# A change to a kernel

A Trainium2 kernel in raw Bass. Each change is traced through the code before it is run; then its result is given, and at the end why.

## The inputs

From the reference program:

~~~python
kernel_name = 'mk_macaron_d1_jaxref_r8_d97eaf'
_drawn_inputs = setup_inputs
def setup_inputs(seed: int=0):
    np.random.seed(seed)
    _w = jnp.asarray
    def _L0_attn_setup():
        import jax, jax.numpy as jnp
        import numpy as np
        HIDDEN = 128
        TILE = 128
        key = jax.random.key(seed)
        ks = jax.random.split(key, 9)
        B, S, D = (2, 512, HIDDEN)
        s = 1.0 / np.sqrt(D)
        return {'batch': jax.random.normal(ks[0], (B, S, D), jnp.float32), 'Wq': jax.random.normal(ks[1], (D, D), jnp.float32) * s, 'bq': jax.random.normal(ks[2], (D,), jnp.float32) * 0.01, 'Wk': jax.random.normal(ks[3], (D, D), jnp.float32) * s, 'bk': jax.random.normal(ks[4], (D,), jnp.float32) * 0.01, 'Wv': jax.random.normal(ks[5], (D, D), jnp.float32) * s, 'bv': jax.random.normal(ks[6], (D,), jnp.float32) * 0.01, 'Wo': jax.random.normal(ks[7], (D, D), jnp.float32) * s, 'bo': jax.random.normal(ks[8], (D,), jnp.float32) * 0.01}
    _L0_attn_in = _L0_attn_setup()
    def _L0_ffn_setup():
        import jax, jax.numpy as jnp
        import numpy as np
        TOP_K = 2
        E = 8
        D = 128
        F = 256
        B, S = (2, 128)
        key = jax.random.key(seed)
        ks = jax.random.split(key, 8)
        sc = 0.02
        return {'x_bsD': jax.random.normal(ks[0], (B, S, D), dtype=jnp.float32), 'router_DE': jax.random.normal(ks[1], (D, E), dtype=jnp.float32) * sc, 'w_in_shared_FD': jax.random.normal(ks[2], (F, D), dtype=jnp.float32) * sc, 'w_out_shared_DF': jax.random.normal(ks[3], (D, F), dtype=jnp.float32) * sc, 'w_swiglu_FD': jax.random.normal(ks[4], (F, D), dtype=jnp.float32) * sc, 'w_in_eDF': jax.random.normal(ks[5], (E, D, F), dtype=jnp.float32) * sc, 'w_swiglu_eDF': jax.random.normal(ks[6], (E, D, F), dtype=jnp.float32) * sc, 'w_out_eFD': jax.random.normal(ks[7], (E, F, D), dtype=jnp.float32) * sc}
    _L0_ffn_in = _L0_ffn_setup()
    _d = {'L0_attn_batch': _L0_attn_in['batch'], 'L0_attn_Wq': _L0_attn_in['Wq'], 'L0_attn_bq': _L0_attn_in['bq'], 'L0_attn_Wk': _L0_attn_in['Wk'], 'L0_attn_bk': _L0_attn_in['bk'], 'L0_attn_Wv': _L0_attn_in['Wv'], 'L0_attn_bv': _L0_attn_in['bv'], 'L0_attn_Wo': _L0_attn_in['Wo'], 'L0_attn_bo': _L0_attn_in['bo'], 'L0_ffn_router_DE': _L0_ffn_in['router_DE'], 'L0_ffn_w_in_shared_FD': _L0_ffn_in['w_in_shared_FD'], 'L0_ffn_w_out_shared_DF': _L0_ffn_in['w_out_shared_DF'], 'L0_ffn_w_swiglu_FD': _L0_ffn_in['w_swiglu_FD'], 'L0_ffn_w_in_eDF': _L0_ffn_in['w_in_eDF'], 'L0_ffn_w_swiglu_eDF': _L0_ffn_in['w_swiglu_eDF'], 'L0_ffn_w_out_eFD': _L0_ffn_in['w_out_eFD']}
    _x0 = _d['L0_attn_batch']
    _d['L0_attn_batch'] = jax.random.normal(jax.random.fold_in(jax.random.key(seed), 1), (16, 512, 128), dtype=_x0.dtype)
    del _x0
    return _d
def setup_inputs(seed=0):
    import zlib
    import numpy as np
    out = dict(_drawn_inputs(seed))
    spreads = {}
    factors = {'L0_attn_bq': 8.0,
     'L0_attn_bk': 8.0,
     'L0_attn_bv': 5.242,
     'L0_attn_bo': 5.433,
     'L0_ffn_router_DE': 8.0,
     'L0_ffn_w_in_shared_FD': 6.836,
     'L0_ffn_w_out_shared_DF': 6.76,
     'L0_ffn_w_swiglu_FD': 6.826,
     'L0_ffn_w_in_eDF': 8.0,
     'L0_ffn_w_swiglu_eDF': 8.0,
     'L0_ffn_w_out_eFD': 8.0}
    for name, (base, spread) in spreads.items():
        noise = np.random.default_rng([zlib.crc32(name.encode()), seed]).standard_normal(out[name].shape)
        drawn = base * np.exp(spread * noise) if base else spread * noise
        out[name] = jnp.asarray(drawn.astype(out[name].dtype))
    for name, factor in factors.items():
        out[name] = (out[name] * factor).astype(out[name].dtype)
    return out
~~~

## The kernel

This version passes the check below. Parts that the changes do not touch are left out, as marked.

~~~python
from contextlib import ExitStack
import concourse.bass as bass
from concourse import mybir
F32 = mybir.dt.float32
F32R = mybir.dt.float32r
BF16 = mybir.dt.bfloat16
I32 = mybir.dt.int32
U32 = mybir.dt.uint32
ACT = mybir.ActivationFunctionType
ALU = mybir.AluOpType
AXX = mybir.AxisListType.X
P = 128
BT = 4
TOPK = 2
# ... lines 15 to 17 left out
    def __init__(self, eng, sem, n=0):
        self.eng, self.sem, self.n = eng, sem, n
    def did(self, ins):
        ins.then_inc(self.sem, 1)
        self.n += 1
        return ins
    def mark(self):
        return self.sem, self.n
    def settle(self):
        self.eng.wait_ge(self.sem, self.n)
def macaron(nc, batch, wq, bq, wk, bk, wv, bv, wo, bo, router, w_in_sh, w_out_sh, w_sw_sh,
            w_in_e, w_sw_e, w_out_e, out):
    B, S, D = batch.shape
    E, _, F = w_in_e.shape
    N = B * S
    T = N // P
    NB = T // BT
    W = BT * P
# ... lines 36 to 38 left out
    CAP = N + 2 * P
    SLOTS = 8
    XB = 10
    NT = TOPK * T // 2 + E - 1
# ... lines 43 to 51 stand in the diff
    ROW = D + 2
    PADS = TOPK * N
    SCALE = float(D) ** -0.5
    SENT = BT * TOPK * 16
    RB = 4
# ... lines 57 to 63 stand in the diff
    FIRST_OF = {lo: g for g, (lo, hi) in enumerate(GROUPS)}
    x_t = batch.rearrange("b (j p) d -> p (b j) d", p=P)
    out_t = out.rearrange("b (j p) d -> p (b j) d", p=P)
    pairs = nc.dram_tensor("pairs", [E * CAP + DUMMY * 2 * P, ROW], F32).ap()
    results = nc.dram_tensor("results", [PADS + (E + DUMMY) * 2 * P, D], F32).ap()
    results_t = results[0:PADS, :].rearrange("(k t p) d -> p k t d", k=TOPK, p=P)
    with ExitStack() as ctx:
        def sb(name, shape, dt=F32, mem=ctx):
            return mem.enter_context(nc.sbuf_tensor(name, shape, dt))
        def sem(name):
            return ctx.enter_context(nc.semaphore(name))
# ... lines 75 to 77 left out
        X = sb("X", [P, T, D])
# ... lines 79 to 89 left out
        ident = sb("ident", [P, P])
        before = sb("before", [P, P], BF16)
# ... lines 92 to 98 stand in the diff
        eps_c = sb("eps_c", [P, 1])
# ... lines 100 to 120 stand in the diff
        TNH = sb("TNH", [P, 2, BT, TOPK])
        HOT = sb("HOT", [P, BT, TOPK, E])
# ... lines 123 to 139 left out
        y_loaded = sems("y_loaded", 2)
        yf_loaded = sems("yf_loaded", YBUFS)
# ... lines 142 to 144 left out
        y_sent = sems("y_sent", XB)
        stored = sems("stored", 2)
# ... lines 147 to 153 left out
        def x_block(b):
            return X[:, BT * b:BT * b + BT, :]
# ... lines 156 to 159 left out
        block = ctx.enter_context(nc.Block())
# ... lines 161 to 181 left out
        def dve_top(dve, st, n):
# ... lines 183 to 185 left out
            for j in range(BT):
                ins = dve.max(TOP[:, n % 2, j, :], SC[:, j, :])
            ins.then_inc(k["topped"], 1)
        def dve_pick(dve, st, n):
            dve.wait_ge(k["topped"], n + 1)
            for j in range(BT):
                ins = dve.max_index(TOPI[:, j, :], TOP[:, n % 2, j, :], SC[:, j, :])
# ... lines 193 to 201 left out
            st.did(dve.tensor_tensor(CUMB[:, :, :], HOTB[:, 1:BT + 1, :], HOTB[:, 0:BT, :], ALU.add))
            st.settle()
            dve.tensor_tensor(CUMB[:, 2:BT, :], CUMB[:, 2:BT, :], CUMB[:, 0:BT - 2, :], ALU.add).then_inc(k["picked"], 1)
# ... lines 205 to 213 stand in the diff
            st.settle()
            with nc.allow_low_precision(reason="row numbers: whole, below 2^24"):
                dve.tensor_reduce(POS[:, buf, :, :], PICK[:, :, :, :], AXX, ALU.add).then_inc(k["placed"], 1)
        def pool_scatter(pool, n, buf, pay, sent):
# ... lines 218 to 220 left out
            for j in range(BT):
                for c in range(TOPK):
                    pool.indirect_dma_start(pairs, bass.IndirectOffsetOnAxis(ap=POS[:, buf, j, c:c + 1], axis=0),
# ... lines 224 to 285 stand in the diff
            st.did(dve.tensor_tensor(packed[:, :, :], to[0:1, 3 * P:3 * P + NTAB].rearrange("a (r u) -> a r u", u=SLOTS),
                                     places[:, :].unsqueeze(1).to_broadcast([1, NW, SLOTS]), ALU.mult))
            st.did(dve.tensor_copy(row_of[:, :], to[0:1, 2 * P:2 * P + NTAB]))
# ... lines 289 to 297 stand in the diff
            pads = [sp.alloc_register(f"pad{ffn}_{e}") for e in range(E)]
            sp.reg_load(pads, pad_at[0:1, :])
# ... lines 300 to 302 left out
            sp.wait_ge(k["padded"], 16 * E * (ffn + 1))
        with ExitStack() as mem:
            PAY = sb("PAY1", [P, RB, TOPK, BT, ROW], mem=mem)
# ... lines 306 to 319 left out
            ST = sb("ST1", [P, T, 6], mem=mem)
            MV = sb("MV1", [P, T, 2], mem=mem)
# ... lines 322 to 324 left out
            def _(sp):
                for g in range(2):
                    lo, hi = GROUPS[g]
                    sp.dma_start(X[:, BT * lo:BT * hi, :], x_t[:, BT * lo:BT * hi, :]).then_inc(x_loaded[g], 16)
                small = k["small_loaded"]
                sp.dma_start(wst[:, 0:2, :], w_in_sh.rearrange("(c p) d -> p c d", p=P)).then_inc(small, 16)
                sp.dma_start(wst[:, 2:4, :], w_sw_sh.rearrange("(c p) d -> p c d", p=P)).then_inc(small, 16)
                sp.dma_start(wst[:, 4:6, :].rearrange("p c d -> p (c d)"), w_out_sh).then_inc(small, 16)
                for n, w in enumerate((wq, wk, wv, wo)):
                    sp.dma_start(wqo[:, n, :], w).then_inc(small, 16)
                for g in range(2, len(GROUPS)):
                    lo, hi = GROUPS[g]
                    sp.dma_start(X[:, BT * lo:BT * hi, :], x_t[:, BT * lo:BT * hi, :]).then_inc(x_loaded[g], 16)
                sp.wait_ge(k["consts"], 1)
                sp.dma_start(pairs[E * CAP:E * CAP + DUMMY * 2 * P, :].rearrange("(e p) r -> p e r", p=P),
                             pad_rows[:, :, :]).then_inc(k["pads_written"], 16)
                st3 = stage[:, :].rearrange("p (e g f) -> p e g f", e=E, g=2)
                sp.dma_start(st3[:, :, 0, :], w_in_e.rearrange("e d f -> d e f")).then_inc(k["weights_loaded"], 16)
                sp.dma_start(st3[:, :, 1, :], w_sw_e.rearrange("e d f -> d e f")).then_inc(k["weights_loaded"], 16)
                sp.dma_start(WOE[:, :].rearrange("p (e c d) -> p e c d", e=E, c=FC),
                             w_out_e.rearrange("e (c p) d -> p e c d", p=P)).then_inc(k["weights_loaded"], 16)
                sp.wait_ge(k["weights_loaded"], 48)
                sp_pad(sp, 0)
            @block.gpsimd
            def _(pool):
                st = Steps(pool, pool_s)
                for m, v in ((ident, 0.0), (before, 1.0), (ones, 1.0), (HOTB, 0.0), (eps_c, EPS)):
                    ins = pool.memset(m[tuple(slice(None) for _ in m.shape)], v)
# ... lines 353 to 356 left out
                st.did(pool.affine_select(out=ident[:, :], in_=ident[:, :], compare_op=ALU.not_equal, fill=1.0,
                                          base=0, pattern=[[-1, P]], channel_multiplier=1))
                st.did(pool.affine_select(out=before[:, :], in_=before[:, :], compare_op=ALU.is_gt, fill=0.0,
                                          base=0, pattern=[[1, P]], channel_multiplier=-1))
                st.did(pool.iota(ints[:, E:2 * E], pattern=[[1, E]], base=0, channel_multiplier=0))
                st.did(pool.iota(ints[:, 0:E], pattern=[[CAP, E]], base=0, channel_multiplier=0))
                st.did(pool.iota(dest[:, :, :], pattern=[[N, TOPK], [P, T]], base=0, channel_multiplier=1))
# ... lines 364 to 370 stand in the diff
                st.did(pool.iota(ints[:, :], pattern=[[P, 2 * E]], base=PADS + 2 * E * P, channel_multiplier=1))
# ... lines 372 to 388 stand in the diff
                    if j == 0:
                        pool.wait_ge(k["normed"], b + 1)
                    pool.tensor_copy(PAY[:, b % RB, 1, j, 0:D], PAY[:, b % RB, 0, j, 0:D]).then_inc(k["pay1"], 1)
                def scatter(n, c):
                    b, j = n // BT, n % BT
                    if j == 0 and c == 0:
                        pool.wait_ge(k["gated"], b + 1)
                        pool.wait_ge(k["placed"], b + 1)
                    if c == 1:
                        pool.wait_ge(k["pay1"], n + 1)
                    pool.indirect_dma_start(
                        pairs, bass.IndirectOffsetOnAxis(ap=POS[:, b % RB, j, c:c + 1], axis=0),
                        PAY[:, b % RB, c, j, :], None).then_inc(scattered1[b % RB], 16)
# ... lines 402 to 466 left out
            def _(dve):
# ... lines 468 to 556 left out
                for i in range(-2, NB + 3):
# ... lines 558 to 573 left out
                    if 0 <= i + 1 < NB:
                        low(i + 1)
                        gate(i + 1)
# ... lines 577 to 583 stand in the diff
                        shared_weights()
# ... lines 585 to 595 left out
            def _(pe):
# ... lines 597 to 701 left out
        def dve_shared_step(dve, i, lo, hi, KH, KL, SSG, HID):
            if lo <= i + 2 < hi:
                b = i + 2
                dve.wait_ge(k["xt_high"], NB - WOVEN + b + 1)
                dve.tensor_tensor(KL[:, b % 2, :], XTR[:, W * b:W * (b + 1)], KH[:, b % 2, :].bitcast(F32),
                                  ALU.subtract).then_inc(k["kept_split"], 1)
            if lo <= i + 1 < hi:
                b = i + 1
                for c in range(FC):
                    dve.wait_ge(k[f"silu{c}"], NB - WOVEN + b + 1)
                    dve.tensor_tensor(HID[:, b % 2, c * W:(c + 1) * W], bank[3 + 2 * c][:, :], SSG[:, c, :], ALU.mult)\
# ... lines 713 to 721 stand in the diff
                mem = ctx if ffn else own
                XS = sb(f"XS{ffn}", [P, XB, 2, ROW], mem=mem)
# ... lines 724 to 730 left out
                halves = 2 * WOVEN if ffn else 0
# ... lines 732 to 734 left out
                tile_at, half_at = [], []
# ... lines 736 to 744 left out
                def half_of(n):
                    return EARLY + half_at.index(n) // 2, half_at.index(n) % 2
# ... lines 747 to 757 stand in the diff
                    return (done + i) // XB
                class Numbers:
# ... lines 760 to 769 left out
                    def ahead(self, i):
# ... lines 771 to 773 left out
                    def expert(self, i):
                        return self.eng.snap(self.numbers[i % 4], min_val=0, max_val=E - 1)
                @block.vector
                def _(dve):
# ... lines 778 to 790 left out
                    def low(n):
                        dve.wait_ge(k["xs_high"], past + n + 1)
                        x = half_x(n) if is_half(n) else bank[tile_at[n] % 2][:, 0:2 * P]
                        dve.tensor_tensor(XSL[:, n % 2, :], x, XSH[:, n % 2, :].bitcast(F32),
                                          ALU.subtract).then_inc(k["xs_low"], 1)
# ... lines 796 to 801 stand in the diff
                           .then_inc(k["half_added"], 1)
                    no.ahead(0)
                    dve.wait_ge(xs_loaded[slot(0)], 16 * (turns(0) + 1))
                    weights(0)
# ... lines 806 to 815 stand in the diff
                            low(i + 2)
# ... lines 817 to 824 left out
                def _(pool):
                    for i in range(NT):
                        u = slot(i)
                        pool.wait_ge(k["e_out"], done + i + 1)
                        for j in range(2):
# ... lines 830 to 840 stand in the diff
                    sp.wait_ge(k["table_done"], ffn + 1)
                    for r in range(NW):
                        sp.reg_load(rows, row_of[0:1, r * SLOTS:(r + 1) * SLOTS])
                        if r == 0:
                            sp.wait_ge(k["shared_added"], NB + EARLY if ffn else NB)
                            sent = scattered2 if ffn else scattered1
                            for n, s in enumerate(sent):
                                sp.wait_ge(s, SENT * len(range(n, NB, len(sent))))
                        for u in range(min(SLOTS, NT - r * SLOTS)):
                            row = sp.snap(rows[u], min_val=0, max_val=E * CAP + (DUMMY - 1) * 2 * P)
                            i = r * SLOTS + u
                            if turns(i):
# ... lines 853 to 870 stand in the diff
                        if j == 0:
                            act.wait_ge(xs_loaded[slot(i)], 16 * (turns(i) + 1))
                        act.activation(XG[:, i % 2, j, :], XS[:, slot(i), j, 0:D], ACT.Copy,
                                       scale=XS[:, slot(i), j, AT_GATE:AT_GATE + 1]).then_inc(k["xs_scaled"], 1)
                    def high(n):
                        if is_half(n):
                            b, h = half_of(n)
                            act.wait_ge(k["xt_copied"], NB * ffn + b + 1)
# ... lines 879 to 958 left out
                            down(i - 1)
# ... lines 960 to 988 stand in the diff
            PAY = sb("PAY2", [P, AB, TOPK, BT, ROW], mem=mem)
            KH = sb("KHa", [P, EARLY, W], F32R, mem=mem)
            KL = sb("KLa", [P, EARLY, W], F32R, mem=mem)
            AN = sb("AN", [P, 2, BT, D], mem=mem)
# ... lines 993 to 996 left out
            PR = sb("PR", [P, 2, BT, W], mem=mem)
# ... lines 998 to 1004 left out
            LA = sb("LA", [P, BT], mem=mem)
            RA = sb("RA", [P, 4, BT], mem=mem)
            NA = sb("NA", [P, 4, BT], mem=mem)
            SR = sb("SR", [P, BT, 6], mem=mem)
            MR = sb("MR", [P, 4, BT, 2], mem=mem)
# ... lines 1010 to 1014 left out
            HID = Y2[:, :, :, :, :].rearrange("p b c j d -> p b (c j d)")
            @block.sync
# ... lines 1017 to 1024 stand in the diff
                def second(b, h):
                    half = slice(h * BT // 2, (h + 1) * BT // 2)
                    if h == 0:
                        pool.wait_ge(k["normed"], NB + b + 1)
                        pool.tensor_copy(PAY[:, b % AB, :, :, AT_DEST:AT_DEST + 1].bitcast(I32),
                                         dest[:, :, BT * b:BT * b + BT].unsqueeze(3))
                    pool.tensor_copy(PAY[:, b % AB, 1, half, 0:D], PAY[:, b % AB, 0, half, 0:D])\
                        .then_inc(k["pay2"], 1)
                def scatter(b, j):
                    if j == 0:
                        pool.wait_ge(k["gated"], NB + b + 1)
                        pool.wait_ge(k["placed"], NB + b + 1)
                    if j % 2 == 0:
                        pool.wait_ge(k["pay2"], 2 * b + j // 2 + 1)
# ... lines 1039 to 1065 stand in the diff
                    dve.tensor_reduce(NM[:, b % 2, a, :], bank[4 + a % 2][:, :].rearrange("p (g c) -> p g c", c=P),
                                      AXX, ALU.max, negate=True).then_inc(m_ready[a], 1)
# ... lines 1068 to 1127 left out
                def early_product(b, c):
                    dve.wait_ge(k[f"silu{c}"], NB + b + 1)
                    dve.tensor_tensor(HID[:, b % 2, c * W:(c + 1) * W], bank[EARLY_BANKS[c][1]][:, :], SSG[:, c, :],
                                      ALU.mult).then_inc(k[f"hid{c}"], 1)
                def early_add(b):
                    dve.wait_ge(k["down"], NB + b + 1)
                    dve.scalar_tensor_tensor(out=x_block(b), in0=bank[7][:, :].rearrange("p (j d) -> p j d", d=D),
# ... lines 1135 to 1142 stand in the diff
                    if 0 <= i < NB:
                        maximum(i, 1)
# ... lines 1145 to 1167 left out
                        early_low(1)
                        early_low(2)
# ... lines 1170 to 1176 stand in the diff
                early_add(0)
                early_product(2, 0)
# ... lines 1179 to 1181 left out
                vec_at[0] = st.n
            @block.scalar
# ... lines 1184 to 1191 stand in the diff
                    act.activation(RA[:, b % 4, :], LA[:, :], ACT.Exp, scale=-0.5).then_inc(k["a_rstd"], 1)
                def normalise(b):
# ... lines 1194 to 1196 left out
                    for j in range(BT):
                        ins = act.activation(AN[:, b % 2, j, :], X[:, BT * b + j, :], ACT.Identity,
                                             bias=NA[:, b % 4, j:j + 1], scale=RA[:, b % 4, j:j + 1])
# ... lines 1200 to 1441 left out
                early_down(1)
                early_down(2)
# ... lines 1444 to 1468 stand in the diff
        with ExitStack() as mem:
            SSG = sb("SSGf", [P, FC, W], mem=mem)
            HID = sb("HIDf", [P, 2, FC * W], mem=mem)
            @block.sync
# ... lines 1473 to 1489 stand in the diff
            @block.scalar
            def _(act):
# ... lines 1492 to 1502 stand in the diff
        "L0_ffn_w_swiglu_FD", "L0_ffn_w_in_eDF", "L0_ffn_w_swiglu_eDF", "L0_ffn_w_out_eFD"]
def kernel(**inputs):
# ... lines 1505 to 1518 left out
~~~

## The check

Each version is built for the chip and then run in the instruction-level simulator with its race detector on. The run must end, and the outputs must be finite and agree with the reference within bounds. A version can fail by a data race, a semaphore race, a deadlock, NaN or inf, wrong values, a read of memory that it has not written, or a refusal by the build. The simulator fills memory that was never written with NaN and refuses most reads of bytes that still belong to an earlier tile.

## Change 1, to the kernel above

~~~diff
--- before.py
+++ after.py
@@ -43,9 +43,8 @@
     NW = -(-NT // SLOTS)
     NTAB = NW * SLOTS
     DUMMY = 8
-    LV = N // (2 * P)
-    PER = 2 * E
-    AHEAD = 4
+    FIRST = E - 1 + TOPK * W // (2 * P)
+    PER = TOPK * W // (2 * P)
     assert NTAB <= P
     assert NTAB - TOPK * T // 2 <= DUMMY
     AT_DEST, AT_GATE = D, D + 1
@@ -57,7 +56,7 @@
     AB = 3
     YBUFS = 4
     EARLY = 3
-    WOVEN = 6
+    WOVEN = 8
     LATE = EARLY + WOVEN
     GROUPS = [(0, 1), (1, 4), (4, 8), (8, 12), (12, 16)]
     LAST_OF = {hi - 1: g for g, (lo, hi) in enumerate(GROUPS)}
@@ -92,7 +91,7 @@
         ones = sb("ones", [P, P], BF16)
         expert_no = sb("expert_no", [P, E])
         region = sb("region", [P, E])
-        next_row = sb("next_row", [P, E])
+        row_after = sb("row_after", [P, NB + 1, E])
         dest = sb("dest", [P, TOPK, T], I32)
         pad_rows = sb("pad_rows", [P, 2 * E, ROW])
         pad_at = sb("pad_at", [1, E], I32)
@@ -100,21 +99,22 @@
         ints = sb("ints", [P, E * 2], I32)
         places = sb("places", [1, SLOTS])
         upto = sb("upto", [P, E, E])
-        lev_no = sb("lev_no", [P, LV])
+        block_no = sb("block_no", [P, NB])
         place_no = sb("place_no", [P, 2])
-        no_one = sb("no_one", [P, 2, E])
-        ints_t = sb("ints_t", [P, LV + 2], I32)
+        ints_t = sb("ints_t", [P, NB + 2], I32)
         packed = sb("packed", [1, NW, SLOTS])
         row_of = sb("row_of", [1, NTAB], I32)
         words_f = sb("words_f", [1, NW])
         words_of = sb("words_of", [1, NW], I32)
-        tcnt = sb("tcnt", [P, 4, E])
-        tcnt_i = sb("tcnt_i", [P, 2, E], I32)
+        tfl = sb("tfl", [P, NB, E])
+        tin = sb("tin", [P, 2, NB, E], I32)
+        opened = sb("opened", [P, NB + 1, E])
+        by_expert = sb("by_expert", [P, 2, E, NB])
+        of_block = sb("of_block", [P, 4, NB])
+        of_expert = sb("of_expert", [P, 5, E])
         tee = sb("tee", [P, E, E])
-        least = sb("least", [P, LV, E])
-        lev_of = sb("lev_of", [P, 3, LV])
-        one_of = sb("one_of", [P, 6])
-        found = sb("found", [P, 3])
+        one_of = sb("one_of", [P, 8])
+        found = sb("found", [P, 2])
         SC = sb("SC", [P, BT, E])
         TOP = sb("TOP", [P, 2, BT, 8])
         TOPI = sb("TOPI", [P, BT, 8], U32)
@@ -205,9 +205,9 @@
         def dve_place(dve, st, n, buf, ranks):
             dve.wait_ge(k["ranked"], n + 1)
             st.did(dve.tensor_tensor(RANK[:, :, :], ranks[:, 64:64 + BT * E].rearrange("p (j e) -> p j e", e=E),
-                                     next_row[:, :].unsqueeze(1).to_broadcast([P, BT, E]), ALU.add))
-            st.settle()
-            dve.tensor_tensor(next_row[:, :], ranks[:, 64 + BT * E:64 + (BT + 1) * E], next_row[:, :], ALU.add)\
+                                     row_after[:, n % NB, :].unsqueeze(1).to_broadcast([P, BT, E]), ALU.add))
+            st.settle()
+            dve.tensor_tensor(row_after[:, n % NB + 1, :], ranks[:, 64 + BT * E:64 + (BT + 1) * E], row_after[:, n % NB, :], ALU.add)\
                 .then_inc(k["rank_taken"], 1)
             st.did(dve.tensor_tensor(PICK[:, :, :, :], HOT[:, :, :, :],
                                      RANK[:, :, :].unsqueeze(2).to_broadcast([P, BT, TOPK, E]), ALU.mult))
@@ -224,62 +224,66 @@
                                             pay[:, c, j, :], None).then_inc(sent, 16)
         def dve_table_ends(dve, st, ffn):
             dve.wait_ge(k["rank_taken"], NB * (ffn + 1))
-            dve.tensor_copy(pad_at[:, :], next_row[0:1, :]).then_inc(k["pads_known"], 1)
-            st.did(dve.tensor_tensor(tcnt[:, 0, :], next_row[:, :], region[:, :], ALU.subtract))
-            st.settle()
-            st.did(dve.tensor_scalar(tcnt_i[:, 0, :], tcnt[:, 0, :], float(2 * P - 1), None, ALU.add))
-            st.settle()
-            st.did(dve.tensor_scalar(tcnt_i[:, 1, :], tcnt_i[:, 0, :], 8, None, ALU.arith_shift_right))
-            st.settle()
-            st.did(dve.tensor_copy(tcnt[:, 1, :], tcnt_i[:, 1, :]))
-            st.settle()
-        def dve_table_levels(dve, st):
-            tiles = tcnt[:, 1, :]
-            total, level, base, which, spare, over = (one_of[:, n:n + 1] for n in range(6))
-            below, here, kept = lev_of[:, 0, :], lev_of[:, 1, :], lev_of[:, 2, :]
-            st.did(dve.tensor_tensor(least[:, :, :], tiles.unsqueeze(1).to_broadcast([P, LV, E]),
-                                     lev_no[:, :].unsqueeze(2).to_broadcast([P, LV, E]), ALU.min))
-            st.did(dve.tensor_reduce(total, tiles, AXX, ALU.add))
-            st.settle()
-            st.did(dve.tensor_reduce(below, least[:, :, :], AXX, ALU.add))
-            st.settle()
-            st.did(dve.tensor_tensor(here, place_no[:, 0:1].to_broadcast([P, LV]), below, ALU.is_ge))
-            st.did(dve.tensor_tensor(over, place_no[:, 0:1], total, ALU.subtract))
-            st.settle()
-            st.did(dve.tensor_reduce(level, here, AXX, ALU.add))
-            st.did(dve.tensor_tensor(kept, here, below, ALU.mult))
-            st.settle()
+            dve.tensor_copy(pad_at[:, :], row_after[0:1, NB, :]).then_inc(k["pads_known"], 1)
+            st.did(dve.tensor_tensor(tfl[:, :, :], row_after[:, 1:NB + 1, :],
+                                     region[:, :].unsqueeze(1).to_broadcast([P, NB, E]), ALU.subtract))
+            st.settle()
+            st.did(dve.tensor_scalar(tin[:, 0, :, :], tfl[:, :, :], float(2 * P - 1), None, ALU.add))
+            st.settle()
+            st.did(dve.tensor_scalar(tin[:, 1, :, :], tin[:, 0, :, :], 8, None, ALU.arith_shift_right))
+            st.settle()
+            st.did(dve.tensor_copy(opened[:, 1:NB + 1, :], tin[:, 1, :, :]))
+            st.settle()
+        def dve_table_starts(dve, st):
+            start, base, which, expert, past_it, tile, seen, at = (one_of[:, n:n + 1] for n in range(8))
+            upto_b, here, kept, this = (of_block[:, n, :] for n in range(4))
+            fresh, held, count, under, mine = (of_expert[:, n, :] for n in range(5))
+            st.did(dve.tensor_reduce(upto_b, opened[:, 1:NB + 1, :], AXX, ALU.add))
+            st.did(dve.tensor_tensor(tfl[:, :, :], opened[:, 1:NB + 1, :], opened[:, 0:NB, :], ALU.subtract))
+            st.settle()
+            st.did(dve.tensor_tensor(here, place_no[:, 0:1].to_broadcast([P, NB]), upto_b, ALU.is_ge))
+            st.settle()
+            st.did(dve.tensor_reduce(start, here, AXX, ALU.add))
+            st.did(dve.tensor_tensor(kept, here, upto_b, ALU.mult))
+            st.settle()
+            st.did(dve.tensor_tensor(this, block_no[:, :], start.to_broadcast([P, NB]), ALU.is_equal))
             st.did(dve.tensor_reduce(base, kept, AXX, ALU.max))
-            st.did(dve.tensor_tensor(tcnt[:, 2, :], tiles, level.to_broadcast([P, E]), ALU.is_ge))
-            st.settle()
+            st.settle()
+            st.did(dve.tensor_tensor(by_expert[:, 0, :, :], tfl[:, :, :].rearrange("p b e -> p e b"),
+                                     this.unsqueeze(1).to_broadcast([P, E, NB]), ALU.mult))
+            st.did(dve.tensor_tensor(by_expert[:, 1, :, :], opened[:, 0:NB, :].rearrange("p b e -> p e b"),
+                                     this.unsqueeze(1).to_broadcast([P, E, NB]), ALU.mult))
             st.did(dve.tensor_tensor(which, place_no[:, 1:2], base, ALU.subtract))
-            st.did(dve.tensor_tensor(tee[:, :, :], upto[:, :, :], tcnt[:, 2, :].unsqueeze(1).to_broadcast([P, E, E]), ALU.mult))
-            st.settle()
-            st.did(dve.tensor_reduce(tcnt[:, 3, :], tee[:, :, :], AXX, ALU.add))
-            st.settle()
-            st.did(dve.tensor_tensor(tcnt[:, 3, :], tcnt[:, 3, :], which.to_broadcast([P, E]), ALU.is_equal))
-            st.settle()
-            st.did(dve.tensor_tensor(tcnt[:, 2, :], tcnt[:, 2, :], tcnt[:, 3, :], ALU.mult))
-            st.settle()
-            st.did(dve.tensor_tensor(tee[:, 0:2, :], tcnt[:, 2, :].unsqueeze(1).to_broadcast([P, 2, E]), no_one[:, :, :], ALU.mult))
-            st.settle()
-            st.did(dve.tensor_reduce(found[:, 0:2], tee[:, 0:2, :], AXX, ALU.add))
-            st.settle()
-            expert, known = found[:, 0:1], found[:, 1:2]
-            st.did(dve.tensor_scalar(spare, known, -1.0, 1.0, ALU.mult, ALU.add))
-            st.did(dve.scalar_tensor_tensor(out=level, in0=level, scalar=-1.0, in1=known, op0=ALU.add, op1=ALU.mult))
-            st.settle()
-            st.did(dve.tensor_tensor(over, over, spare, ALU.mult))
-            st.did(dve.scalar_tensor_tensor(out=which, in0=spare, scalar=float(E), in1=expert, op0=ALU.mult, op1=ALU.add))
-            st.settle()
-            st.did(dve.tensor_tensor(level, level, over, ALU.add))
-            st.did(dve.tensor_scalar(which, which, float(CAP), None, ALU.mult))
-            st.settle()
-            dve.scalar_tensor_tensor(out=found[:, 2:3], in0=level, scalar=float(2 * P), in1=which,
+            st.settle()
+            st.did(dve.tensor_reduce(fresh, by_expert[:, 0, :, :], AXX, ALU.add))
+            st.did(dve.tensor_reduce(held, by_expert[:, 1, :, :], AXX, ALU.add))
+            st.settle()
+            st.did(dve.tensor_tensor(tee[:, :, :], upto[:, :, :], fresh.unsqueeze(1).to_broadcast([P, E, E]), ALU.mult))
+            st.settle()
+            st.did(dve.tensor_reduce(count, tee[:, :, :], AXX, ALU.add))
+            st.settle()
+            st.did(dve.tensor_tensor(under, which.to_broadcast([P, E]), count, ALU.is_gt))
+            st.settle()
+            st.did(dve.tensor_reduce(expert, under, AXX, ALU.add))
+            st.did(dve.tensor_tensor(count, count, under, ALU.mult))
+            st.settle()
+            st.did(dve.tensor_reduce(past_it, count, AXX, ALU.max))
+            st.did(dve.tensor_tensor(mine, expert_no[:, :], expert.to_broadcast([P, E]), ALU.is_equal))
+            st.settle()
+            st.did(dve.tensor_tensor(mine, mine, held, ALU.mult))
+            st.did(dve.tensor_tensor(which, which, past_it, ALU.subtract))
+            st.did(dve.tensor_scalar(at, expert, float(CAP), None, ALU.mult))
+            st.did(dve.tensor_scalar(found[:, 0:1], expert, float(E - 1), None, ALU.min))
+            st.settle()
+            st.did(dve.tensor_reduce(seen, mine, AXX, ALU.add))
+            st.settle()
+            st.did(dve.scalar_tensor_tensor(out=tile, in0=which, scalar=-1.0, in1=seen, op0=ALU.add, op1=ALU.add))
+            st.settle()
+            dve.scalar_tensor_tensor(out=found[:, 1:2], in0=tile, scalar=float(2 * P), in1=at,
                                      op0=ALU.mult, op1=ALU.add).then_inc(k["tabled"], 1)
         def pe_table(pe, ffn, to):
             pe.wait_ge(k["tabled"], ffn + 1)
-            pe.transpose(to[0:1, 2 * P:3 * P], found[:, 2:3], ident[:, :])
+            pe.transpose(to[0:1, 2 * P:3 * P], found[:, 1:2], ident[:, :])
             pe.transpose(to[0:1, 3 * P:4 * P], found[:, 0:1], ident[:, :]).then_inc(k["table_turned"], 1)
         def dve_table_rows(dve, st, ffn, to):
             dve.wait_ge(k["table_turned"], ffn + 1)
@@ -289,9 +293,7 @@
             st.settle()
             st.did(dve.tensor_reduce(words_f[:, :], packed[:, :, :], AXX, ALU.add))
             st.settle()
-            st.did(dve.tensor_copy(words_of[:, :], words_f[:, :]))
-            st.settle()
-            dve.tensor_copy(next_row[:, :], region[:, :]).then_inc(k["table_done"], 1)
+            dve.tensor_copy(words_of[:, :], words_f[:, :]).then_inc(k["table_done"], 1)
         def sp_pad(sp, ffn):
             sp.wait_ge(k["pads_known"], ffn + 1)
             sp.wait_ge(k["consts"], 2)
@@ -364,7 +366,7 @@
                 st.settle()
                 st.did(pool.tensor_copy(expert_no[:, :], ints[:, E:2 * E]))
                 st.did(pool.tensor_copy(region[:, :], ints[:, 0:E]))
-                st.did(pool.tensor_copy(next_row[:, :], ints[:, 0:E]))
+                st.did(pool.tensor_copy(row_after[:, 0, :], ints[:, 0:E]))
                 st.settle()
                 pool.memset(pad_rows[:, :, :], 0.0).then_inc(k["prep_done"], 1)
                 pool.wait_ge(k["prep_done"], 2)
@@ -372,17 +374,16 @@
                 st.settle()
                 pool.tensor_copy(pad_rows[:, :, D:D + 1].bitcast(I32), ints[:, :].unsqueeze(2)).then_inc(k["consts"], 1)
                 st.did(pool.memset(upto[:, :, :], 1.0))
-                st.did(pool.iota(ints_t[:, 0:LV], pattern=[[1, LV]], base=0, channel_multiplier=0))
-                st.did(pool.iota(ints_t[:, LV:LV + 2], pattern=[[1, 2]], base=0, channel_multiplier=1))
-                st.did(pool.memset(no_one[:, 1, :], 1.0))
-                st.did(pool.tensor_copy(no_one[:, 0, :], expert_no[:, :]))
+                st.did(pool.iota(ints_t[:, 0:NB], pattern=[[1, NB]], base=0, channel_multiplier=0))
+                st.did(pool.iota(ints_t[:, NB:NB + 2], pattern=[[1, 2]], base=0, channel_multiplier=1))
+                st.did(pool.memset(opened[:, 0, :], 0.0))
                 for u in range(SLOTS):
                     st.did(pool.memset(places[:, u:u + 1], float(E ** u)))
                 st.settle()
                 st.did(pool.affine_select(out=upto[:, :, :], in_=upto[:, :, :], compare_op=ALU.is_ge, fill=0.0,
                                           base=0, pattern=[[1, E], [-1, E]], channel_multiplier=0))
-                st.did(pool.tensor_copy(lev_no[:, :], ints_t[:, 0:LV]))
-                st.did(pool.tensor_copy(place_no[:, :], ints_t[:, LV:LV + 2]))
+                st.did(pool.tensor_copy(block_no[:, :], ints_t[:, 0:NB]))
+                st.did(pool.tensor_copy(place_no[:, :], ints_t[:, NB:NB + 2]))
                 pool.wait_ge(pool_s, st.n)
                 def second(n):
                     b, j = n // BT, n % BT
@@ -577,7 +578,7 @@
                         dve_place(dve, st, i + 1, (i + 1) % RB, bank[7])
                         if i + 1 == NB - 1:
                             dve_table_ends(dve, st, 0)
-                            dve_table_levels(dve, st)
+                            dve_table_starts(dve, st)
                     if i == NB - 1:
                         dve_table_rows(dve, st, 0, bank[7])
                     if i == -1:
@@ -713,9 +714,15 @@
                        .then_inc(k[f"hid{c}"], 1)
             if lo <= i < hi:
                 dve.wait_ge(k["down"], NB - WOVEN + i + 1)
+                dve.wait_ge(k["combined"], i + 1)
                 dve.scalar_tensor_tensor(out=x_block(i), in0=bank[6][:, :].rearrange("p (j d) -> p j d", d=D),
                                          scalar=0.5, in1=x_block(i), op0=ALU.mult, op1=ALU.add)\
                    .then_inc(k["shared_added"], 1)
+        def store_place(b):
+            done = PER * b + FIRST + 16
+            if b < EARLY:
+                return done
+            return max(done, -(-2 * (b - EARLY + 1) * NT // (2 * WOVEN + 1)) + XB + 6)
         def experts(ffn):
             done = NT * ffn
             with ExitStack() as own:
@@ -747,11 +754,17 @@
                 def half_x(n):
                     b, h = half_of(n)
                     return XTR[:, W * b + 2 * P * h:W * b + 2 * P * (h + 1)]
-                arrived = {PER * (b + 1) - 1 + XB: b for b in range(AHEAD)}
-                summed_at = {PER * (b + 1) + 4: b for b in range(AHEAD)}
-                used_at = {PER * (b + 1) + 12: b for b in range(AHEAD - 1)}
-                stored_at = {PER * (b + 2) + XB + 6: b for b in range(2)}
-                assert max(summed_at) < NT and max(used_at) < NT and PER * AHEAD <= NT
+                def quarters_at(i):
+                    return [(b, i - (PER * b + FIRST - 1 + XB)) for b in range(NB - 1)
+                            if 0 <= i - (PER * b + FIRST - 1 + XB) < 4]
+                summed_at = {PER * b + FIRST + 6: b for b in range(NB)}
+                joined_at = {PER * b + FIRST + 7: b for b in range(NB)}
+                halved_at = {PER * b + FIRST + 8 + h: (b, h) for b in range(NB) for h in range(2)}
+                stored_at = {store_place(b): b for b in range(LATE)}
+                assert PER * (NB - 1) + FIRST == NT
+                def joins_first(b, n):
+                    t = PER * b + FIRST + 7
+                    return t < NT and tile_at.index(t) <= n + 1
                 def slot(i):
                     return (done + i) % XB
                 def turns(i):
@@ -796,6 +809,8 @@
                     def half_add(n):
                         b, h = half_of(n)
                         dve.wait_ge(k["e_down"], past + n + 1)
+                        if joins_first(b, n):
+                            dve.wait_ge(k["combined"], b + 1)
                         half = X[:, BT * b + 2 * h:BT * b + 2 * h + 2, :]
                         dve.scalar_tensor_tensor(out=half, in0=bank[6 + n % 2][:, 0:2 * D].rearrange("p (j d) -> p j d", d=D),
                                                  scalar=0.5, in1=half, op0=ALU.mult, op1=ALU.add)\
@@ -806,10 +821,18 @@
                     for i in range(-2, ALL):
                         if 0 <= i:
                             product(i)
-                            if tile_at[i] in used_at and ffn:
-                                dve_results(dve, used_at[tile_at[i]])
-                            elif tile_at[i] in used_at:
-                                dve_moments(dve, st, used_at[tile_at[i]])
+                            t = tile_at[i]
+                            if ffn and t in summed_at:
+                                dve_sum(dve, summed_at[t])
+                            elif ffn and t in joined_at:
+                                b = joined_at[t]
+                                dve_results(dve, b, sum(half_of(n)[0] <= b for n in half_at if n + 1 < i))
+                            elif t in summed_at:
+                                total(dve, summed_at[t])
+                            elif t in joined_at:
+                                added(dve, joined_at[t])
+                            if not ffn and t in halved_at and halved_at[t][0] < IN_FIRST:
+                                dve_moments(dve, st, *halved_at[t])
                         if i + 3 < ALL and not is_half(i + 3):
                             no.ahead(tile_at[i + 3])
                         if i + 2 < ALL:
@@ -830,11 +853,6 @@
                             pool.indirect_dma_start(
                                 results, bass.IndirectOffsetOnAxis(ap=XS[:, u, j, AT_DEST:AT_DEST + 1].bitcast(U32), axis=0),
                                 YO[:, u, j, :], None).then_inc(y_sent[u], 16)
-                        if i in summed_at and ffn:
-                            pool_sum(pool, summed_at[i])
-                        elif i in summed_at:
-                            pool_total(pool, summed_at[i])
-                            pool_added(pool, summed_at[i])
                 @block.sync
                 def _(sp):
                     rows = [sp.alloc_register(f"row{ffn}_{i}") for i in range(SLOTS)]
@@ -853,18 +871,18 @@
                                 sp.wait_ge(y_sent[slot(i)], 32 * turns(i))
                             sp.dma_start(XS[:, slot(i), :, :], pairs[ds(row, 2 * P), :].rearrange("(j p) r -> p j r", p=P))\
                                 .then_inc(xs_loaded[slot(i)], 16)
-                            if i in arrived and ffn:
-                                sp_results(sp, arrived[i])
-                            elif i in arrived:
-                                sp_rows(sp, arrived[i])
-                            if i in stored_at and ffn:
+                            for b, q in quarters_at(i):
+                                (sp_results if ffn else sp_rows)(sp, b, q)
+                            if ffn and i in stored_at:
                                 sp_store(sp, stored_at[i])
-                    for i in range(NT - XB, PER * AHEAD):
-                        sp.wait_ge(y_sent[slot(i)], 32 * (turns(i) + 1))
-                    if ffn:
-                        sp_results(sp, AHEAD - 1)
-                    else:
-                        sp_rows(sp, AHEAD - 1)
+                    for i in range(NT, NT + XB):
+                        sp.wait_ge(y_sent[slot(i - XB)], 32 * (turns(i - XB) + 1))
+                        for b, q in quarters_at(i):
+                            (sp_results if ffn else sp_rows)(sp, b, q)
+                        if ffn and i in stored_at:
+                            sp_store(sp, stored_at[i])
+                    for q in range(4):
+                        (sp_results if ffn else sp_rows)(sp, NB - 1, q)
                 @block.scalar
                 def _(act):
                     def scale(i, j):
@@ -960,29 +978,30 @@
         front = ctx.enter_context(ExitStack())
         Y2 = sb("Y2", [P, 2, TOPK, BT, D], mem=front)
         SA = sb("SA", [P, BT, 6], mem=front)
-        MA = sb("MA", [P, 4, BT, 2], mem=front)
-        def sp_rows(sp, b):
-            if b >= 2:
+        MA = sb("MA", [P, NB, BT, 2], mem=front)
+        IN_FIRST = (NT - FIRST - 10) // PER + 1
+        def sp_rows(sp, b, q):
+            if q == 0 and b >= 2:
                 sp.wait_ge(k["a_added"], b - 1)
-            for c in range(TOPK):
-                sp.dma_start(Y2[:, b % 2, c, :, :], results_t[:, c, BT * b:BT * b + BT, :])\
-                    .then_inc(y_loaded[b % 2], 16)
-        def pool_total(pool, b):
-            pool.wait_ge(y_loaded[b % 2], 32 * (b // 2 + 1))
-            pool.tensor_tensor(Y2[:, b % 2, 0, :, :], Y2[:, b % 2, 0, :, :], Y2[:, b % 2, 1, :, :], ALU.add)\
+            c, at = q // 2, q % 2 * BT // 2
+            sp.dma_start(Y2[:, b % 2, c, at:at + BT // 2, :],
+                         results_t[:, c, BT * b + at:BT * b + at + BT // 2, :]).then_inc(y_loaded[b % 2], 16)
+        def total(eng, b):
+            eng.wait_ge(y_loaded[b % 2], 64 * (b // 2 + 1))
+            eng.tensor_tensor(Y2[:, b % 2, 0, :, :], Y2[:, b % 2, 0, :, :], Y2[:, b % 2, 1, :, :], ALU.add)\
                 .then_inc(k["summed"], 1)
-        def pool_added(pool, b):
-            pool.wait_ge(k["summed"], b + 1)
-            pool.tensor_tensor(x_block(b), x_block(b), Y2[:, b % 2, 0, :, :], ALU.add)\
+        def added(eng, b):
+            eng.wait_ge(k["summed"], b + 1)
+            eng.tensor_tensor(x_block(b), x_block(b), Y2[:, b % 2, 0, :, :], ALU.add)\
                 .then_inc(k["a_added"], 1)
-        def dve_moments(dve, st, b):
+        def dve_moments(dve, st, b, h):
             dve.wait_ge(k["a_added"], b + 1)
-            for j in range(BT):
+            for j in range(h * BT // 2, (h + 1) * BT // 2):
                 ins = dve.bn_stats(SA[:, j, :], x_tile(b, j).rearrange("p a d -> p (a d)"))
             st.did(ins)
             st.settle()
-            for j in range(BT):
-                ins = dve.bn_aggr(MA[:, b % 4, j, :], SA[:, j, :])
+            for j in range(h * BT // 2, (h + 1) * BT // 2):
+                ins = dve.bn_aggr(MA[:, b, j, :], SA[:, j, :])
             ins.then_inc(k["a_stats"], 1)
         experts(0)
         with front, ExitStack() as mem:
@@ -1017,8 +1036,6 @@
             def _(sp):
                 for u, s in enumerate(y_sent):
                     sp.wait_ge(s, 32 * len(range(u, NT, XB)))
-                for b in range(AHEAD, NB):
-                    sp_rows(sp, b)
                 sp_pad(sp, 1)
             @block.gpsimd
             def _(pool):
@@ -1039,27 +1056,25 @@
                     for c in range(TOPK):
                         pool.indirect_dma_start(pairs, bass.IndirectOffsetOnAxis(ap=POS[:, b % AB, j, c:c + 1], axis=0),
                                                 PAY[:, b % AB, c, j, :], None).then_inc(scattered2[b % AB], 16)
-                for i in range(AHEAD - 8, NB):
-                    if 0 <= i < NB:
-                        second(i, 0)
-                        scatter(i, 0)
-                    if 0 <= i + 8 < NB:
-                        pool_total(pool, i + 8)
-                    if 0 <= i < NB:
-                        scatter(i, 1)
-                        second(i, 1)
-                        scatter(i, 2)
-                    if 0 <= i + 8 < NB:
-                        pool_added(pool, i + 8)
-                    if 0 <= i < NB:
-                        scatter(i, 3)
+                for b in range(NB):
+                    if PER * b + FIRST + 6 >= NT:
+                        total(pool, b)
+                    if PER * b + FIRST + 7 >= NT:
+                        added(pool, b)
+                for i in range(NB):
+                    second(i, 0)
+                    scatter(i, 0)
+                    scatter(i, 1)
+                    second(i, 1)
+                    scatter(i, 2)
+                    scatter(i, 3)
             @block.vector
             def _(dve):
                 st = Steps(dve, vec, vec_at[0])
                 dve.wait_ge(k["table_done"], 1)
                 def shift(b):
                     dve.wait_ge(k["a_rstd"], b + 1)
-                    dve.scalar_tensor_tensor(out=NA[:, b % 4, :], in0=MA[:, b % 4, :, 0], scalar=-1.0, in1=RA[:, b % 4, :],
+                    dve.scalar_tensor_tensor(out=NA[:, b % 4, :], in0=MA[:, b, :, 0], scalar=-1.0, in1=RA[:, b % 4, :],
                                              op0=ALU.mult, op1=ALU.mult).then_inc(k["a_shift"], 1)
                 def maximum(b, a):
                     dve.wait_ge(s_made[a], b + 1)
@@ -1135,8 +1150,9 @@
                                              scalar=0.5, in1=x_block(b), op0=ALU.mult, op1=ALU.add)\
                        .then_inc(k["shared_added"], 1)
                 for i in range(-3, NB + 3):
-                    if AHEAD - 1 <= i + 3 < NB:
-                        dve_moments(dve, st, i + 3)
+                    if IN_FIRST <= i + 3 < NB:
+                        dve_moments(dve, st, i + 3, 0)
+                        dve_moments(dve, st, i + 3, 1)
                     if 0 <= i - 1 < NB:
                         weigh(i - 1)
                         scale(i - 1, 0)
@@ -1170,7 +1186,7 @@
                 dve_table_ends(dve, st, 1)
                 early_product(0, 0)
                 early_product(0, 1)
-                dve_table_levels(dve, st)
+                dve_table_starts(dve, st)
                 early_product(1, 0)
                 early_product(1, 1)
                 dve_table_rows(dve, st, 1, bank[1])
@@ -1184,8 +1200,8 @@
             def _(act):
                 act.preload_act_table_set("natural_log_exp_and_others")
                 def deviation_a(b):
-                    act.wait_ge(k["a_stats"], b + 1)
-                    act.activation(LA[:, :], MA[:, b % 4, :, 1], ACT.Ln, bias=eps_c[:, :]).then_inc(k["a_log"], 1)
+                    act.wait_ge(k["a_stats"], 2 * (b + 1))
+                    act.activation(LA[:, :], MA[:, b, :, 1], ACT.Ln, bias=eps_c[:, :]).then_inc(k["a_log"], 1)
                     if b >= 4:
                         act.wait_ge(k["a_normed"], b - 3)
                     act.wait_ge(k["a_log"], b + 1)
@@ -1444,25 +1460,27 @@
         KH = sb("KHf", [P, 2, W], F32R)
         KL = sb("KLf", [P, 2, W], F32R)
         YF = sb("YF", [P, YBUFS, TOPK, BT, D])
-        def sp_results(sp, b):
-            if b >= YBUFS:
+        def sp_results(sp, b, q):
+            if q == 0 and b >= YBUFS:
                 sp.wait_ge(k["combined"], b - YBUFS + 1)
-            for c in range(TOPK):
-                sp.dma_start(YF[:, b % YBUFS, c, :, :], results_t[:, c, BT * b:BT * b + BT, :])\
-                    .then_inc(yf_loaded[b % YBUFS], 16)
+            c, at = q // 2, q % 2 * BT // 2
+            sp.dma_start(YF[:, b % YBUFS, c, at:at + BT // 2, :],
+                         results_t[:, c, BT * b + at:BT * b + at + BT // 2, :]).then_inc(yf_loaded[b % YBUFS], 16)
         def sp_store(sp, b):
             sp.wait_ge(k["combined"], b + 1)
-            sp.dma_start(out_t[:, BT * b:BT * (b + 1), :], x_block(b)).then_inc(stored[(b + 1) % 2], 16)
-        def pool_sum(pool, b):
-            pool.wait_ge(yf_loaded[b % YBUFS], 32 * (b // YBUFS + 1))
-            pool.tensor_tensor(YF[:, b % YBUFS, 0, :, :], YF[:, b % YBUFS, 0, :, :], YF[:, b % YBUFS, 1, :, :],
-                               ALU.add).then_inc(k["summed"], 1)
-        def dve_results(dve, b):
+            if b >= LATE:
+                sp.wait_ge(k["shared_added"], NB - WOVEN + b + 1)
+            elif b >= EARLY:
+                sp.wait_ge(k["half_added"], 2 * (b - EARLY + 1))
+            sp.dma_start(out_t[:, BT * b:BT * (b + 1), :], x_block(b)).then_inc(stored[b % 2], 16)
+        def dve_sum(dve, b):
+            dve.wait_ge(yf_loaded[b % YBUFS], 64 * (b // YBUFS + 1))
+            dve.tensor_tensor(YF[:, b % YBUFS, 0, :, :], YF[:, b % YBUFS, 0, :, :], YF[:, b % YBUFS, 1, :, :],
+                              ALU.add).then_inc(k["summed"], 1)
+        def dve_results(dve, b, halves):
             dve.wait_ge(k["summed"], NB + b + 1)
-            if b >= LATE:
-                dve.wait_ge(k["shared_added"], NB - WOVEN + b + 1)
-            elif b >= EARLY:
-                dve.wait_ge(k["half_added"], 2 * (b - EARLY + 1))
+            if EARLY <= b < LATE and halves > 2 * (b - EARLY):
+                dve.wait_ge(k["half_added"], halves)
             dve.tensor_tensor(x_block(b), x_block(b), YF[:, b % YBUFS, 0, :, :], ALU.add)\
                .then_inc(k["combined"], 1)
         experts(1)
@@ -1473,17 +1491,11 @@
             def _(sp):
                 for u, s in enumerate(y_sent):
                     sp.wait_ge(s, 32 * len(range(u, 2 * NT, XB)))
-                for b in range(AHEAD, NB + 3):
-                    if b < NB:
-                        sp_results(sp, b)
-                    if b >= 5:
-                        sp_store(sp, b - 3)
+                for b in range(NB):
+                    if b >= LATE or store_place(b) >= NT + XB:
+                        sp_store(sp, b)
                 for s in stored:
                     sp.wait_ge(s, 16 * NB // 2)
-            @block.gpsimd
-            def _(pool):
-                for b in range(AHEAD, NB):
-                    pool_sum(pool, b)
             @block.tensor
             def _(pe):
                 pe_shared(pe, LATE, NB, KH, KL, HID)
@@ -1492,11 +1504,12 @@
                 act_shared(act, LATE, NB, KH, SSG)
             @block.vector
             def _(dve):
-                ahead = AHEAD - 1
+                ahead = (NT - FIRST - 8) // PER + 1
                 for i in range(LATE - 1, NB):
                     dve_shared_step(dve, i, LATE, NB, KH, KL, SSG, HID)
-                    while ahead < NB and (ahead < LATE or ahead <= i) and (ahead < AHEAD + 2 * (i - LATE) or i == NB - 1):
-                        dve_results(dve, ahead)
+                    if ahead < NB and i >= LATE + 1:
+                        dve_sum(dve, ahead)
+                        dve_results(dve, ahead, 2 * WOVEN)
                         ahead += 1
 _INS = ["L0_attn_batch", "L0_attn_Wq", "L0_attn_bq", "L0_attn_Wk", "L0_attn_bk", "L0_attn_Wv", "L0_attn_bv",
         "L0_attn_Wo", "L0_attn_bo", "L0_ffn_router_DE", "L0_ffn_w_in_shared_FD", "L0_ffn_w_out_shared_DF",
~~~

### Trace

1. The hunks in order.
 - Constants: `LV` and `AHEAD` go, `FIRST` is new, `PER` is redefined, and `WOVEN` goes from 6 to 8.
 - `next_row` becomes `row_after[P, NB+1, E]`, and the table scratch is replaced.
 - `dve_place`, `dve_table_ends` and the new `dve_table_starts` use these. `pe_table` reads the two columns of `found`. `dve_table_rows` drops the `next_row` reset.
 - Pool constants: `row_after[:,0]`, `opened[:,0]`, `block_no`.
 - `dve_shared_step` waits on `combined`. `store_place` is new.
 - `experts`: dicts by tile, quarter loads, and `joins_first`. Sums move from Pool to Vector.
 - `sp_rows`, `total`, `added` and `dve_moments` change; `MA` gets NB slots.
 - Pool runs only the last `total`/`added` calls, before the second-layer scatters. Vector runs the last moments. `a_stats` waits are doubled.
 - `sp_results`, `sp_store`, `dve_sum`, `dve_results` and the final blocks change.

2. Numbers: N=8192, T=64, NB=16, W=512, E=8, NT=64+7=71, PER=4, FIRST=11. The assert 4*15+11=71 holds. NW=9, NTAB=72.

3. Is the tile table right? After block b the tiles opened number at most 4(b+1)+7=4b+11, so tiles 0 to 4b+10 hold all its rows. In `dve_table_starts`, `start` counts the blocks with `upto_b <= place`, `base` is the tiles before that block, and `which` = place+1-base. The inclusive prefix `count` with `is_gt` gives the expert, and `tile` = which-past_it-1+seen. For a place past the total, `this` is all zero, `under` is all ones, expert is 8 and tile is place-total. That address lies in the dummy rows, and `found[:,0:1]` is clipped to 7. Packed base-8 words stay below 2^24. The values are right.

4. Who writes the new names first? `row_after[:,0,:]` is written on Pool before `prep_done`, where `next_row` was. `opened[:,0,:]`, `block_no` and `place_no` are written beside `upto`, ahead of Pool's settling wait and all scatter work. Index 0 is never overwritten, since `n % NB + 1` is at least 1, so the dropped reset is not needed at n=16. Each dependent table step has `st.settle()` between. `tin` takes the int32 shift as `tcnt_i` did. The new buffers add only a few KiB per partition, with `least` and others gone; the whole sum is not printed.

5. Do quarter loads read finished rows? `quarters_at(i)` gives block b at i=4b+20+q. Before it, the tile i load waits `y_sent[slot(i)] >= 32*turns(i)`, that is tile i-10=4b+10, and earlier trips covered earlier tiles. Block 14 is at 76 to 79, in the tail that runs to 80. Block 15 follows i=80, after tile 70. All complete counts, so the reads are covered.

6. Can the Vector sums block the pipeline? Block b is summed after product of tile 4b+17. Its last quarter needs tile 4b+13 sent, whose product is earlier. Block 13 is summed at 69 and joined at 70, and needs tile 65. `sp_rows(b,0)` waits for block b-2, joined at tile 4b+10, before SP trip 4b+20. No cycle appears in the printed lines. The `y_loaded` target 64*(b//2+1) matches four DMAs.

7. Moments: h=0 at 4b+19 and h=1 at 4b+20. IN_FIRST=50//4+1=13, and block 12 ends at 68. Blocks 13 to 15 are in the attention loop. Two increments per block meet `2 * (b + 1)`. Each `MA` slot is used once.

8. Second layer: `combined` is incremented by Vector alone. Joins for 0 to 13 happen in `experts(1)`, and 14 and 15 at i=12 and 13 of the last loop. The `combined` waits for shared step 14 and 15 are then met. `store_place` gives 27, 31, 35, 39, 43, 47, 51, 58, 67, 75, 83: distinct, with 83 left to the tail. `stored` gets 8 stores per parity, meeting 128. `half_added` and `joins_first` are complementary if `half_add(n)` runs at trip n+1; the call is left out.

9. Which engines increment `summed` and `a_added` in the first layer? Vector does `total` and `added` for 0 to 13. Pool does them where 4b+17>=71 and 4b+18>=71, that is blocks 14 and 15. Both counters now have two producers, so their order has to be established.

10. `summed`: Pool reaches `total(pool, 14)` after its wait for `e_out` of tile 70, which needs product(70). On Vector, `total(13)` is issued between product(69) and product(70). The Trainium skill's TensorE page calls the Vector queue strict FIFO, so the 14th increment comes from Vector before Pool's. This counter closes.

11. `a_added`: `added(dve, 13)` is issued after product(70), as the last item of the last trip. What orders Pool's `added(pool, 14)` behind it? Pool's chain is `e_out` 71 (from product(70)), `y_loaded[0] >= 512`, then `summed >= 15`. The loads of block 14 are issued at trips 76 to 79 after `a_added >= 13`, which is block 12, and after tiles 66 to 69 are sent. `summed` 15 needs `total(13)`, not `added(13)`. None of these has `added(13)` in its past, unless the hidden evacuation incrementing `e_out` were on Vector after it, which no printed line shows.

12. Who waits in that window? `sp_rows(sp, 15, 0)` waits `a_added >= 14`, meaning block 13 joined. The count 13 plus Pool's increment for block 14 also makes 14. SP could then refill `Y2[:, 1]` while `added(dve, 13)` still reads it. `dve_moments(13)` waits on the same count, but on Vector itself, behind its own join. The normal timing favours Vector, so values would likely be right, but SP's wait can be met by different increments. The old code had every increment on Pool.

13. Forecast: the values, the table and the slot counts hold. The fault met first is the two-producer counter `a_added`, with blocks 13 and 14 unordered across Vector and Pool; the data race on `Y2` is its consequence. Doubt remains over hidden lines near `e_out` and how strictly the detector treats the pair.

Verdict before the run: it fails with a semaphore race (chance of passing: 36 in 100).

### Result

The version failed with a semaphore race.

~~~text
SemaphoreRace: Pool (I-8964) increments semaphore 157:a_added from 14 to 15 and is not ordered after SP (I-5260)'s wait for it >= 14, which can be met by DVE (I-4101) (incremented it to 14) and also by this update: on hardware the wait may pass after either.
~~~

## Trying a fix

Steps 11 and 12 found it. SP (I-5260) waits `a_added` >= 14 in `sp_rows(sp, 15, 0)`, DVE (I-4101) is `added(dve, 13)`, and Pool (I-8964) is `added(pool, 14)`. A repair can put block 14 behind block 13's increment. A wait before `total(pool, b)` does so and also covers `summed`.

~~~diff
--- before.py
+++ after.py
@@ -1059,4 +1059,5 @@
                 for b in range(NB):
                     if PER * b + FIRST + 6 >= NT:
+                        pool.wait_ge(k["a_added"], b)
                         total(pool, b)
                     if PER * b + FIRST + 7 >= NT:
~~~

For block 14 Pool now waits for 14, which only the Vector joins of blocks 0 to 13 supply; its increment to 15 is then ordered after the increments SP counted. For block 15 the wait is for Pool's own 15. Vector's join of block 13 needs only tiles up to 65 and nothing from this Pool block, so no deadlock appears. The main risk is a fault hidden behind this one, likely in second-layer lines left out. Chance of passing: 77 in 100.

The patched version failed with a data race.

~~~text
RaceCondition: Single-core race (core 0)
WRITE(PAY2) without proper synchronization with prior op READ(YO0) that updates y_sent0 to 256, but this WRITE only waited on y_sent0 >= 224. The prior op is SDMA packets on SWDGE queue 0 (qPoolDynamic) engines 0,1,2,3,4,5,6,7,8,9,10,11,12,13,14,15 (#269 on engine 0).
Prior Instruction I-4600 :  PL DMACopy out=[dt.float32@results_set:[[128, 20480], [1, 128]]] in=[dt.float32@YO0_set+128:[[2560, 128], [1, 128]], dt.uint32@XS0_set+258:[[2600, 128], [1, 1]], R[Pool_last_index_4598]] queue=qPoolDynamic mode=Copy oob_is_err=True cce_op=AluOpType.bypass single_packet=False ant_dge_precooked=False  update:S[y_sent0]+=16
Current Instruction I-9774 : DVE Reciprocal wait:S[vector_steps]>=252 out=[dt.float32@PAY2_set+2209:[[3120, 128], [130, 8]]] in=[dt.float32@GE_set:[[16, 128], [1, 2], [2, 4]]]  update:S[gated]++1
~~~

### A second try, on top of the first

The semaphore race is gone; a fault it hid now shows. PAY2 reuses bytes of YO0 (likely directly, both scratch). I-4600 is tile 70's scatter, reading YO0 slot 0: tiles 0, 10, ..., 70 are 8, so `y_sent0` reaches 256. DVE's I-9774 writes gates at PAY2+2209 = 2*1040 + 129, `b % AB` of 2, knowing only 224. Formerly `dve_moments` of block 4 waited on `a_added`, hence on rows SP loaded after all `y_sent` counts. The change starts these moments at `IN_FIRST`, 13, at i=10, so earlier gates lack that order. A repair can give Vector the full counts before its attention writes. The head of its block does, and covers what follows `a_shift`; Pool already has them through block 15's rows.

~~~diff
--- before.py
+++ after.py
@@ -1074,4 +1074,6 @@
                 st = Steps(dve, vec, vec_at[0])
                 dve.wait_ge(k["table_done"], 1)
+                for u, s in enumerate(y_sent):
+                    dve.wait_ge(s, 32 * len(range(u, NT, XB)))
                 def shift(b):
                     dve.wait_ge(k["a_rstd"], b + 1)
~~~

Vector now waits for 256 on slot 0 and 224 on the other nine before any attention write. Those scatters need only products already issued, so no cycle appears. Second-layer scatters, which raise the same counts, come after Vector's later products, so no new semaphore race is expected. The remaining risk is another reuse hidden by this stop, on Scalar before `a_shift` or in the second layer. Chance of passing: 76 in 100.

The patched version passed the check.

The patched version passed, so both reported races are gone; it was not run on a chip. The two waits cure the faults. Each stands earlier than its reported pair needs: Pool's sum of block 14 no longer overlaps Vector's join of block 13, nor does Vector's first attention work overlap the last scatters. The ten `y_sent` waits were not tested alone. "needs only tiles up to 65" holds for data; the join is issued behind `product(70)`. That `PAY2` takes bytes that `YO0` held follows from the message; the line that allocates `YO0` is left out, so "likely directly" was a guess.

## Why change 1 failed

The deciding rule for the first fault is that a wait which one increment meets must not also be satisfiable by a further increment that is ordered neither after the wait nor after the increments it counted. In the kernel before the change, `pool_total` and `pool_added` kept all these increments on one queue.

The second fault has another rule: scratch reused by a later buffer may be written by a compute engine, here Vector, only after every DMA that reads the old bytes is known complete, which its full completion count shows. The DMA page of the Trainium skill says that only the full count shows that all engines of a DMA are done. Before the change, Vector got those counts indirectly, through rows that SP loaded after its own `y_sent` waits. Moving the loads of blocks 4 to 15 and the moments of blocks 4 to 12 into `experts(0)` took that chain away from the early attention steps.

On a chip, an early pass would let SP refill `Y2[:, 1]` while Vector still reads it. The overview page of the Trainium skill calls engines independent processors, so nothing forbids it. Pool must, however, finish tile 70's work, await loads and sum first, so a harmful order looks unlikely; not run.

The trace in hindsight. The forecast was right, by the right cause. Steps 11 and 12 decided it. Step 8 rested on the left-out call of `half_add`, and step 11 on the unprinted lines that increment `e_out`. The result settles that the `e_out` lines gave no ordering the checker accepts, and that it objects to this pair. The trace did not ask what the earlier loads and moments took from the reuse of `YO0` by `PAY2`; the first try's run brought that second fault to light. The patched version's pass supports steps 3 to 8. The `Y2` overwrite is a consequence and was not reported; in the patched version Pool's increment for block 14 waits for the join of block 13, so SP's wait can no longer pass early.

To carry over. When some iterations of a counted update move to another engine, find the boundary count and check that the second engine's first increment is ordered behind the first engine's last one, as in the repair, or after every wait for that count, such as the wait in `sp_rows`. When loads or waits move earlier, also check which reuse of scratch memory they were ordering, and see that the first writer is still ordered behind the full counts, by a wait of its own, as here, or through another engine that has waited for them.
